# A change to a kernel

A Trainium2 kernel in Tile. Each change is traced through the code before it is run; then its result is given, and at the end why.

## The inputs

The reference program's inputs, by name, type and shape:

~~~text
x: float32 [128, 128, 256]
adj: float32 [128, 128, 128]
L0_gnn_w_se: float32 [3, 256]
L0_gnn_b_se: float32 [3]
L0_gnn_conv1_w: float32 [256, 256, 1]
L0_gnn_bn1_g: float32 [256]
L0_gnn_bn1_b: float32 [256]
L0_gnn_bn1_m: float32 [256]
L0_gnn_bn1_v: float32 [256]
L0_gnn_conv2_w: float32 [256, 256, 17]
L0_gnn_bn2_g: float32 [256]
L0_gnn_bn2_b: float32 [256]
L0_gnn_bn2_m: float32 [256]
L0_gnn_bn2_v: float32 [256]
L0_gnn_w_msg: float32 [256, 256]
L0_gnn_b_msg: float32 [256]
L0_gnn_w_ih: float32 [768, 512]
L0_gnn_b_ih: float32 [768]
L0_gnn_w_hh: float32 [768, 256]
L0_gnn_b_hh: float32 [768]
L1_gnn_W1: float32 [5, 256, 512]
L1_gnn_b1: float32 [5, 512]
L1_gnn_W2: float32 [5, 512, 256]
L1_gnn_b2: float32 [5, 256]
L1_gnn_fusion_w: float32 [5]
~~~

## The kernel

This version passes the check below. Parts that the changes do not touch are left out, as marked.

~~~python
from contextlib import ExitStack
import numpy as np
import concourse.bass as bass
import concourse.tile as tile
from concourse import mybir
from concourse._compat import with_exitstack
FP = mybir.dt.float32
AF = mybir.ActivationFunctionType
ALU = mybir.AluOpType
PSUM = bass.MemoryType.PSUM
DRAM = bass.MemoryType.DRAM
B, N, D = 128, 128, 256
TAPS, PAD = 17, 8
HID = 512
EPS = 1e-5
P = 128
GB = 4
NQ = B // GB
F = 48
OB = F - TAPS + 1
NB = N // OB
BG = P // NB
BQ = BG // GB
NBAT = B // BG
NF = F // 2 - 1
HB = NB // 2 * F
SB = 16
QS = SB // GB
NBLK = B // SB
GROUPS = [list(range(25)), list(range(9)), [0, 9, 10, 11, 12, 13, 14],
          [6, 7, 8, 12, 13, 14], [3, 4, 5, 9, 10, 11]]
NG = len(GROUPS)
SIZES = [len(g) for g in GROUPS]
OFFS = [sum(SIZES[:i]) for i in range(NG)]
NR = sum(SIZES)
NN = 25
RP = 64
WIDE = 32
def _runs():
    out = []
    for g, nodes in enumerate(GROUPS):
        i = 0
        while i < len(nodes):
            j = i
            while j + 1 < len(nodes) and nodes[j + 1] == nodes[j] + 1:
                j += 1
            out.append((OFFS[g] + i, nodes[i], j - i + 1))
            i = j + 1
    return out
# ... lines 50 to 118 left out
    at, o = {}, 0
    for name, a in parts.items():
        at[name] = (o, o + a.shape[1])
        o += a.shape[1]
    return np.concatenate(list(parts.values()), 1).astype(np.float32), at
CONSTS, CAT = _constants()
CFIRST = CAT["tap"][1]
VECS = [("bn1_g", 2), ("bn1_b", 2), ("bn1_m", 2), ("bn1_v", 2), ("bn2_g", 2), ("bn2_b", 2),
# ... lines 127 to 131 left out
NVEC = _o
class Lane:
    def __init__(self, programs, ahead=1, weight=1.0):
        self.waiting, self.ahead, self.weight = list(programs), ahead, weight
        self.running = []
        self.done = 0.0
    def fill(self, now):
        while self.waiting and len(self.running) < self.ahead:
            self.running.append([self.waiting.pop(0), now])
        return bool(self.running)
    def first(self):
        return min(self.running, key=lambda r: r[1])
class Order:
    def __init__(self):
        self.now = 0.0
    def run(self, *lanes, until=None):
        for lane in lanes:
            lane.done = 0.0
        while True:
            live = [lane for lane in lanes if lane.fill(self.now)]
            if not live or (until is not None and until not in live):
                return
            live.sort(key=lambda lane: lane.done / lane.weight)
            picks = [(lane, lane.first()) for lane in live]
            lane, r = next((p for p in picks if p[1][1] <= self.now),
                           min(picks, key=lambda p: p[1][1]))
            self.now = max(self.now, r[1])
            step = next(r[0], None)
            if step is None:
                lane.running.remove(r)
                continue
            self.now += step[0]
            lane.done += step[0]
            r[1] = self.now + step[1]
@with_exitstack
def kernel_body(ctx: ExitStack, tc: tile.TileContext, x, adj, consts, vecs, w_se, conv1_w,
# ... lines 168 to 170 left out
    dr = ctx.enter_context(tc.tile_pool(name="dr", bufs=1, space=DRAM))
    cp = ctx.enter_context(tc.tile_pool(name="cp", bufs=1))
    wp = ctx.enter_context(tc.tile_pool(name="wp", bufs=1))
    f2 = ctx.enter_context(tc.tile_pool(name="f2", bufs=2))
    pgat = ctx.enter_context(tc.tile_pool(name="pgat", bufs=3, space=PSUM))
    ptmp = ctx.enter_context(tc.tile_pool(name="ptmp", bufs=5, space=PSUM))
    hTd = [dr.tile([P, 2, 512], FP, name=f"hTd{q}") for q in range(NQ)]
    wfd = dr.tile([F, D, D], FP, name="wfd")
    xmd = [dr.tile([P, 2, 512], FP, name=f"xmd{q}") for q in range(BQ)]
    yd = [dr.tile([P, F, D], FP, name=f"yd{b}") for b in range(NBAT)]
    x1d = [dr.tile([SB, WIDE, D], FP, name=f"x1d{b}") for b in range(NBLK)]
    cst = cp.tile([P, CONSTS.shape[1]], FP, name="cst")
    nc.scalar.dma_start(out=cst[:, :CFIRST], in_=consts[:, :CFIRST])
    vec = cp.tile([P, NVEC], FP, name="vec")
    nc.scalar.dma_start(out=vec, in_=vecs)
    def c(name):
        a, b = CAT[name]
        return cst[:, a:b]
    def v(name, i=None):
        a, b = VAT[name]
        return vec[:, a:b] if i is None else vec[:, a + i:a + i + 1]
    ident = c("ident")
    fwd, inv = c("fwd"), c("inv")
    def weight(pool, src, shape, pattern, name, eng, **kw):
        t = pool.tile(shape, FP, name=name)
        eng.dma_start(out=t, in_=src.rearrange(pattern, p=P, **kw))
        return t
    c1w = wp.tile([P, 2, D], FP, name="c1w")
    wse = wp.tile([P, 2, 67], FP, name="wse")
    wmsg = wp.tile([P, 2, D], FP, name="wmsg")
    bmsg = cp.tile([P, D], FP, name="bmsg")
    def load_late():
        nc.sync.dma_start(out=wse, in_=w_se.rearrange("(k p) o -> p k o", p=P))
        nc.sync.dma_start(out=cst[:, CFIRST:], in_=consts[:, CFIRST:])
        nc.sync.dma_start(out=wmsg, in_=w_msg.rearrange("(k p) o -> p k o", p=P))
        nc.sync.dma_start(out=bmsg, in_=b_msg.partition_broadcast(P))
    scl, sft = {}, {}
    brz = cp.tile([P, 4], FP, name="brz")
    brow = cp.tile([P, D], FP, name="brow")
    wse9 = wp.tile([P, 2, WIDE], FP, name="wse9")
    embb = cp.tile([P, 4], FP, name="embb")
    emb = c("emb")
    def moments(src, tag):
        st = f2.tile([P, 4, 6], FP, tag=tag + "st", name="st")
        mv = f2.tile([P, 4, 2], FP, tag=tag + "mv", name="mv")
        rs = f2.tile([P, 4], FP, tag=tag + "rs", name="rs")
        for t in range(4):
            nc.vector.bn_stats(st[:, t], src[:, t])
            nc.vector.bn_aggr(mv[:, t], st[:, t])
        nc.vector.tensor_scalar(rs, mv[:, :, 1], EPS, None, op0=ALU.add)
        nc.gpsimd.tensor_tensor(rs, rs, c("mhalf")[:, :4], ALU.pow)
        return mv, rs
    def normalize(dst, src, mv, rs):
        for t in range(4):
            nc.vector.tensor_scalar(dst[:, t], src[:, t], mv[:, t, 0:1], rs[:, t:t + 1],
                                    op0=ALU.subtract, op1=ALU.mult)
    def fold():
        s = cp.tile([P, 4], FP, name="s_bn")
        t = cp.tile([P, 4], FP, name="t_bn")
# ... lines 230 to 238 left out
        prow = ptmp.tile([P, 4, P], FP, tag="tmp", name="prow")
        wide = tw.tile([P, 4, P], FP, tag="wide", name="wide", bufs=1)
# ... lines 241 to 252 left out
        for slot, (i, k) in ((0, (0, 0)), (1, (0, 1)), (3, (1, 1)), (4, (1, 0))):
# ... lines 254 to 267 left out
    def fold_embedding():
        nc.vector.memset(wse9, 0.0)
        for role in range(3):
            nc.vector.tensor_copy(wse9[:, :, 3 * role:3 * role + 3], wse[:, :, :3])
        pbs = ptmp.tile([P, 512], FP, tag="tmp", name="pbs")
        nc.tensor.matmul(pbs[:, :1], c("sel"), v("b_se"), start=True, stop=True)
        bse = cp.tile([P, 1], FP, name="bse")
        nc.vector.tensor_copy(bse, pbs[:, :1])
        nc.vector.scalar_tensor_tensor(embb, emb[:, 4:8], bse, emb[:, 8:12],
                                       op0=ALU.mult, op1=ALU.add)
        yield 1.5, 0.0
    lab = ExitStack()
    ab = lab.enter_context(tc.tile_pool(name="ab", bufs=2, side="right"))
    xf = lab.enter_context(tc.tile_pool(name="xf", bufs=1, side="right"))
    LATE = {}
    X = xf.tile([P, 2, F, P], FP, name="X")
    XA, MOM, LOADED = {}, {}, set()
    A_DONE, B_DONE, G_DONE, C_DONE = set(), set(), {-1}, set()
    def load_x(t, q):
        for j in range(GB):
            nc.sync.dma_start(out=t[j * WIDE:(j + 1) * WIDE],
                              in_=x[q * GB + j].rearrange("(t n) c -> n t c", n=WIDE))
    def load_xa(q):
        LOADED.add(q)
        XA[q] = ab.tile([P, 4, D], FP, tag="xa", name=f"xa{q}")
        load_x(XA[q], q)
    def stage_a(q):
        while q // BQ and q // BQ - 1 not in B_DONE:
            yield 0.0, 1.0
        for n in range(q, min(q + 2, NQ)):
            if n not in LOADED:
                load_xa(n)
        if q not in MOM:
            MOM[q] = moments(XA[q], "a")
            normalize(XA[q], XA[q], *MOM[q])
            yield 0.0, 6.0
        xn = XA.pop(q)
        nxt = q + 1 if (q + 1) % BQ else None
        hT = ab.tile([P, 2, 512], FP, tag="hTa", name=f"hTa{q}", bufs=1)
        for cc in range(2):
            ph = ptmp.tile([P, 4, GB, WIDE], FP, tag="tmp", name=f"ph{q}_{cc}")
            for t in range(4):
                nc.tensor.transpose(ph[:, t].rearrange("p j n -> p (j n)"),
                                    xn[:, t, cc * P:(cc + 1) * P], ident)
            nc.scalar.activation(
                hT[:, cc].rearrange("p (j t n) -> p t j n", j=GB, t=4), ph, AF.Relu)
        yield 0.9, 1.5
        if q + 2 < NQ:
            load_xa(q + 2)
        nc.gpsimd.dma_start(out=hTd[q], in_=hT)
        h1 = ab.tile([P, GB, D], FP, tag="h1", name=f"h1{q}", bufs=1)
        for h in range(2):
            pc = ptmp.tile([P, 2, D], FP, tag="tmp", name=f"pc{q}_{h}")
            for i in range(2):
                for k in range(2):
                    nc.tensor.matmul(pc[:, i], hT[:, k, (2 * h + i) * N:(2 * h + i + 1) * N],
                                     c1w[:, k], start=(k == 0), stop=(k == 1))
            s = slice(2 * h, 2 * h + 2)
            nc.vector.tensor_tensor(h1[:, s], pc, brow[:, None, :].to_broadcast([P, 2, D]),
                                    ALU.add)
            nc.scalar.activation(h1[:, s], h1[:, s], AF.Relu)
            if h and nxt:
                MOM[nxt] = moments(XA[nxt], "a")
            yield 1.75, 1.6 * h
        for h in range(2):
            for k in range(2):
                pf = ptmp.tile([P, 2, D], FP, tag="tmp", name=f"pf{q}_{k}_{h}")
                for i in range(2):
                    nc.tensor.matmul(pf[:, i, :F * NB], h1[:, 2 * h + i, k * P:(k + 1) * P],
                                     fwd, start=True, stop=True)
                g0 = (q % BQ * GB + 2 * h) * NB
                dst = X[:, k, :, g0:g0 + 2 * NB].rearrange("p f (g b) -> p f g b", b=NB)
                src = pf[:, :, :F * NB].rearrange("p g (f b) -> p f g b", b=NB)
                if (k, h) == (0, 0):
                    nc.vector.tensor_copy(dst, src)
                else:
                    nc.scalar.activation(dst, src, AF.Copy)
            if h and nxt:
                normalize(XA[nxt], XA[nxt], *MOM[nxt])
            yield 1.3, 1.5 * h
        A_DONE.add(q)
    mid = ExitStack()
    tw = mid.enter_context(tc.tile_pool(name="tw", bufs=2))
    wts = []
    def load_taps(n, *engines):
        wt = tw.tile([P, 16, D], FP, tag="wt", name=f"wt{n}", bufs=4)
        src = conv2_w.rearrange("(r n i) t o -> n t r i o", r=4, n=4)[n]
        for r in range(4):
            engines[r % len(engines)].dma_start(out=wt[32 * r:32 * r + 16], in_=src[:16, r])
        engines[0].dma_start(out=wt[16::32], in_=src[16])
        wts.append(wt)
    def tap_weights():
        yield 0.0, 0.0
        for n in range(4):
# ... lines 362 to 364 left out
            for m in range(8):
                if m % 4 == 0:
                    ws = tw.tile([P, 2, 8, D], FP, tag="ws", name=f"ws{n}_{m}")
                pws = [ptmp.tile([P, 2, D], FP, tag="tmp", name=f"pw{n}_{m}_{h}")
# ... lines 369 to 383 left out
        wg = ctx.enter_context(tc.tile_pool(name="wg", bufs=1, reuse_waits="tile"))
        LATE["wrz"] = wg.tile([P, 7, 3, D], FP, name="wrz")
        LATE["wn"] = wg.tile([P, 7, 2, P], FP, name="wn")
        LATE["whn"] = wg.tile([P, 2, D], FP, name="whn")
        LATE["io"] = ctx.enter_context(tc.tile_pool(name="io", bufs=2, reuse_waits="tile"))
        LATE["fr"] = ctx.enter_context(tc.tile_pool(name="fr", bufs=1, reuse_waits="tile"))
        LATE["xf"] = lab.enter_context(
            tc.tile_pool(name="xw", bufs=3, side="right", reuse_waits="tile"))
    def stage_b(bat):
        while not all(q in A_DONE for q in range(bat * BQ, (bat + 1) * BQ)):
            yield 0.0, 0.5
        while "xf" not in LATE:
            yield 0.0, 0.5
        if bat == 0:
            yield 0.0, 12.0
        WF, xf = {}, LATE["xf"]
        def load_w(f):
            w = WF[f] = xf.tile([P, 2, 3, D], FP, tag="wf", name=f"wf{bat}_{f}")
            for k in range(2):
                nc.sync.dma_start(out=w[:, k, :2], in_=wfd[f::NF + 1, k * P:(k + 1) * P]
                                  .rearrange("s p o -> p s o"))
        XS = {}
        def add(f):
            XS[f] = xf.tile([P, 2, P], FP, tag="xs", name=f"xs{bat}_{f}", bufs=2)
            nc.gpsimd.tensor_tensor(XS[f], X[:, :, 2 * f], X[:, :, 2 * f + 1], ALU.add)
            nc.gpsimd.tensor_tensor(WF[f][:, :, 2], WF[f][:, :, 0], WF[f][:, :, 1], ALU.add)
        def product(ps, xk, f, s):
            for k in range(2):
                nc.tensor.matmul(ps, xk(k), WF[f][:, k, s], start=(k == 0), stop=(k == 1))
        for f in range(2):
            load_w(f)
        yield 0.0, 4.0
        late = None
        for f in range(NF + 1):
            if f + 2 <= NF:
                load_w(f + 2)
            if f < NF:
                add(f + 1)
            y = xf.tile([P, 2, D], FP, tag="y", name=f"y{bat}_{f}")
            pa = ptmp.tile([P, 2, D], FP, tag="tmp", name=f"pa{bat}_{f}")
            for s in range(2):
                product(pa[:, s], lambda k: X[:, k, 2 * f + s], f, s)
            if f == 0:
                nc.vector.tensor_copy(y, pa)
            else:
                pac = xf.tile([P, 2, D], FP, tag="pac", name=f"pac{bat}_{f}", bufs=2)
                nc.scalar.activation(pac, pa, AF.Copy)
                pb = ptmp.tile([P, D], FP, tag="tmp", name=f"pb{bat}_{f}")
                xs = XS.pop(f)
                product(pb, lambda k: xs[:, k], f, 2)
                nc.vector.tensor_sub(y[:, 0], pac[:, 0], pac[:, 1])
                nc.vector.tensor_add(pac[:, 0], pac[:, 0], pac[:, 1])
                nc.vector.tensor_sub(y[:, 1], pb, pac[:, 0])
            WF.pop(f)
            if late is not None:
                nc.gpsimd.dma_start(out=yd[bat][:, 2 * f - 2:2 * f], in_=late)
            late = y
            yield 1.7 if f == 0 else 2.6, 1.0
        nc.gpsimd.dma_start(out=yd[bat][:, F - 2:F], in_=late)
        B_DONE.add(bat)
    IN, IN2, X1, N_DONE = {}, {}, {}, set()
    def load_n(q):
        hT = LATE["io"].tile([P, 2, 512], FP, tag="hT", name=f"hT{q}")
        nc.sync.dma_start(out=hT, in_=hTd[q])
        ad = LATE["io"].tile([P, GB, N], FP, tag="adj", name=f"adj{q}")
        nc.sync.dma_start(out=ad, in_=adj[q * GB:(q + 1) * GB].rearrange("b n m -> n b m"))
        return hT, ad
    TH = {}
    def sums(name, q, x):
        t = LATE["fr"].tile([P, 4, D], FP, tag=name, name=f"{name}{q}")
        nc.vector.tensor_sub(t[:, 0], x[:, 0, D:], x[:, 0, :D])
        nc.vector.tensor_sub(t[:, 1], x[:, 1, D:], t[:, 0])
        nc.vector.tensor_sub(t[:, 2], x[:, 1, D:], x[:, 0, D:])
        nc.vector.tensor_sub(t[:, 3], t[:, 1], x[:, 1, :D])
        return t
    def load_yt(q, h):
        if q < NQ and q // BQ in B_DONE:
            IN2[q, h] = LATE["io"].tile([HB, GB, D], FP, tag="yt", name=f"yt{q}_{h}")
            x0 = (q % BQ * 2 + h) * GB
            nc.sync.dma_start(
                out=IN2[q, h],
                in_=yd[q // BQ].rearrange("(x b) f c -> (b f) x c", b=NB // 2)[:, x0:x0 + GB])
    def neighbours(q, hT, ad, xm):
        pse = ptmp.tile([P, 512], FP, tag="tmp", name=f"pse{q}")
# ... lines 468 to 471 left out
        ef = LATE["fr"].tile([P, 4, N], FP, tag="ef", name=f"ef{q}")
        for i in range(4):
            if i % 2 == 0:
                nc.vector.tensor_scalar(ef[:, i], pse[:, :N], emb[:, i:i + 1], embb[:, i:i + 1],
                                        op0=ALU.mult, op1=ALU.add)
            else:
                nc.scalar.activation(ef[:, i], pse[:, :N], AF.Identity, scale=emb[:, i:i + 1],
                                     bias=embb[:, i:i + 1])
        lr = LATE["fr"].tile([P, 2, N], FP, tag="lr", name=f"lr{q}")
# ... lines 481 to 483 left out
        for h in range(2):
            pm = ptmp.tile([P, 2, D], FP, tag="tmp", name=f"pm{q}_{h}")
            for i in range(2):
                j = 2 * h + i
                for k in range(2):
                    nc.tensor.matmul(pm[:, i], hT[:, k, j * N:(j + 1) * N], wmsg[:, k],
                                     start=(k == 0), stop=(k == 1))
            msg = LATE["fr"].tile([P, 2, D], FP, tag=f"msg{h}", name=f"msg{q}_{h}")
            nc.vector.tensor_tensor(msg, pm, bmsg[:, None, :].to_broadcast([P, 2, D]), ALU.add)
            nc.scalar.activation(msg, msg, AF.Relu)
            msgs.append(msg)
            yield 1.75, 0.0
        pds = [ptmp.tile([P, 2, N], FP, tag="tmp", name=f"pd{q}_{j}") for j in range(GB)]
        aT = LATE["fr"].tile([P, GB, N], FP, tag="aT", name=f"aT{q}")
        for j in range(GB):
            rows = slice(j * WIDE, (j + 1) * WIDE)
            nc.tensor.matmul(pds[j][:, 0], lr[rows, 0], lr[rows, 1], start=True, stop=True)
        for j in range(GB):
            nc.tensor.transpose(pds[j][:, 1], ad[:, j], ident)
        for j in range(GB):
            nc.scalar.activation(aT[:, j], pds[j][:, 0], AF.Exp)
            nc.vector.tensor_mul(aT[:, j], aT[:, j], pds[j][:, 1])
        yield 0.9, 3.0
        for h in range(2):
            px = ptmp.tile([P, 2, 2, N], FP, tag="tmp", name=f"px{q}_{h}")
            for i in range(2):
                for dc in range(2):
                    nc.tensor.matmul(px[:, dc, i], msgs[h][:, i, dc * P:(dc + 1) * P],
                                     aT[:, 2 * h + i], start=True, stop=True)
            nc.vector.tensor_copy(xm[:, :, h * 256:(h + 1) * 256],
                                  px.rearrange("p d i n -> p d (i n)"))
            yield 0.9, 0.0
    def early(q):
        while q not in A_DONE:
            yield 0.0, 0.5
        if q not in IN:
            IN[q] = load_n(q)
            yield 0.0, 6.0
        hT, ad = IN.pop(q)
        if q + 1 < BQ and q + 1 in A_DONE:
            IN[q + 1] = load_n(q + 1)
        xm = LATE["fr"].tile([P, 2, 512], FP, tag="xnmp", name=f"xnmp{q}", bufs=2)
        yield from neighbours(q, hT, ad, xm)
        nc.gpsimd.dma_start(out=xmd[q], in_=xm)
    def stage_n(q):
        if q < BQ:
            hT = LATE["io"].tile([P, 2, 512], FP, tag="hT", name=f"hT{q}")
            nc.sync.dma_start(out=hT, in_=hTd[q])
            xm = LATE["fr"].tile([P, 2, 512], FP, tag="xnmp", name=f"xms{q}", bufs=2)
            nc.sync.dma_start(out=xm, in_=xmd[q])
            yield 0.0, 4.0
        else:
            while q not in A_DONE:
                yield 0.0, 1.0
            hT, ad = load_n(q)
            yield 0.0, 4.0
            xm = LATE["fr"].tile([P, 2, 512], FP, tag="xnmp", name=f"xnmp{q}", bufs=2)
            yield from neighbours(q, hT, ad, xm)
        IN[q] = hT, xm
    def stage_c(q):
        while not (q - 1 in G_DONE and q in IN):
            yield 0.0, 0.5
        hT, xm = IN.pop(q)
        while q // BQ not in B_DONE:
            yield 0.0, 1.0
        if (q, 0) not in IN2:
            load_yt(q, 0)
            load_yt(q, 1)
            yield 0.0, 6.0
        fr = LATE["fr"]
        th = TH.pop(q) if q in TH else sums("th", q, hT)
        xc = fr.tile([P, 2, 512], FP, tag="xc", name=f"xc{q}")
        for h in range(2):
            yt = IN2.pop((q, h))
            s = slice(h * D, (h + 1) * D)
            pc = ptmp.tile([P, 2, D], FP, tag="tmp", name=f"pi{q}_{h}")
            for co in range(2):
                for a in range(GB):
                    nc.tensor.matmul(pc[:, co, a * 64:(a + 1) * 64], yt[:, a, co * P:(co + 1) * P],
                                     inv[:HB], start=True, stop=True)
            for co in range(2):
                nc.vector.scalar_tensor_tensor(xc[:, co, s], pc[:, co], scl["bn2"][:, co:co + 1],
# ... lines 566 to 571 left out
        def factor(i, x, t):
            return ((x[:, 0, :D], x[:, 1, :D], x[:, 1, D:])[i] if i < 3
                    else t[:, (3, 0, 1, 2)[i - 3]])
        def part(ps, w, i, xs, first, last):
            n = [(m, o) for m in range(w.shape[3] // P) for o in xs]
            for j, (m, (k, x, t)) in enumerate(n):
                nc.tensor.matmul(ps[:, m], w[:, i, k, m * P:(m + 1) * P], factor(i, x, t),
                                 start=first and j == 0, stop=last and j == len(n) - 1)
        def product(w, i, xs):
            ps = bank(w, i)
            part(ps, w, i, xs, True, True)
            return ps
        def bank(w, i):
            return pgat.tile([P, w.shape[3] // P, D], FP, tag="gat", name=f"p{w.shape[3]}{q}_{i}")
        def sigmoid(dst, src, b):
            for m in range(2):
                nc.scalar.activation(dst[:, m], src[:, m], AF.Sigmoid, bias=brz[:, b + m:b + m + 1])
        xs = [(0, hT, None), (2, xm, None), (1, xc, None)]
        r = fr.tile([P, 2, 512], FP, tag="r", name=f"r{q}")
        u2 = fr.tile([P, 2, D], FP, tag="u2", name=f"u2{q}")
        u3 = fr.tile([P, 2, D], FP, tag="u3", name=f"u3{q}")
        r1, r2 = r[:, :, :D], r[:, :, D:]
        ps = [bank(wrz, i) for i in range(2)]
        for i in range(2):
            part(ps[i], wrz, i, xs[:2], True, False)
            yield 1.75, 0.0
        for i in range(2):
            part(ps[i], wrz, i, xs[2:], False, True)
        nc.scalar.activation(u2, ps[0], AF.Copy)
        nc.vector.tensor_tensor(r1, u2, ps[1], ALU.add)
        sigmoid(r1, r1, 0)
        tm = sums("tm", q, xm)
        yield 1.75, 0.0
        nc.scalar.activation(r2, product(wrz, 2, xs), AF.Copy)
        tcs = sums("tc", q, xc)
        yield 2.6, 0.0
# ... lines 608 to 614 left out
        yield 2.6, 0.0
        while q and q - 1 not in C_DONE:
            yield 0.0, 0.5
        z = fr.tile([P, 2, 512], FP, tag="z", name=f"z{q}")
# ... lines 619 to 623 left out
        xt = LATE["io"].tile([P, 4, D], FP, tag="xt", name=f"xt{q}", bufs=1)
# ... lines 625 to 628 left out
        for dc in range(2):
            pg = pgat.tile([P, 512], FP, tag="gat", name=f"pg{q}_{dc}")
            for k in range(2):
                nc.tensor.matmul(pg, whn[:, k, dc * P:(dc + 1) * P], hT[:, k],
                                 start=(k == 0), stop=(k == 1))
            nc.vector.scalar_tensor_tensor(r[:, dc], pg, v("b_hh", 4 + dc), r[:, dc],
                                           op0=ALU.add, op1=ALU.mult)
            if dc and q + 1 in IN:
                TH[q + 1] = sums("th", q + 1, IN[q + 1][0])
            yield 1.75, 0.0
        xs = [(1, xm, tm), (0, xc, tcs)]
        u2 = fr.tile([P, 2, D], FP, tag="u2", name=f"v2{q}")
        u3 = fr.tile([P, 1, D], FP, tag="u3", name=f"v3{q}")
        v1, v2 = u2[:, 0:1], u2[:, 1:2]
        r11, r12, r21, r22 = r[:, 0:1, :D], r[:, 0:1, D:], r[:, 1:2, :D], r[:, 1:2, D:]
        nc.scalar.activation(v1, product(wn, 0, xs), AF.Copy)
        yield 0.87, 0.2
        nc.vector.tensor_tensor(v2, v1, product(wn, 5, xs), ALU.add)
# ... lines 647 to 662 left out
        for dc in (1, 0):
            nc.scalar.activation(r[:, dc], r[:, dc], AF.Tanh, bias=v("b_ih", 4 + dc))
            d = fr.tile([P, 512], FP, tag=f"u{2 + dc}", name=f"d{q}_{dc}")
            nc.gpsimd.tensor_sub(d, hT[:, dc], r[:, dc])
            nc.gpsimd.tensor_mul(d, d, z[:, dc])
            pat = "p (j t n) -> p t j n"
            nc.gpsimd.tensor_add(z[:, dc].rearrange("p (t j n) -> p t j n", t=4, j=GB),
                                 d.rearrange(pat, j=GB, t=4),
                                 r[:, dc].rearrange(pat, j=GB, t=4))
        G_DONE.add(q)
        yield 0.87, 9.0
        direct = X1.get(q // QS)
        for h in range(2):
            po = ptmp.tile([P, 2, D], FP, tag="tmp", name=f"po{q}_{h}")
            for i in range(2):
                t = 2 * h + i
                for dc in (1, 0):
                    nc.tensor.transpose(po[:, i, dc * P:(dc + 1) * P],
                                        z[:, dc, t * P:(t + 1) * P], ident)
            if h == 0 and direct is not None:
                nc.vector.tensor_add(direct[:, q % QS], xt[:, 0], po[:, 0])
                nc.vector.tensor_add(xt[:, 1], xt[:, 1], po[:, 1])
            else:
                nc.vector.tensor_add(xt[:, 2 * h:2 * h + 2], xt[:, 2 * h:2 * h + 2], po)
        yield 0.9, 1.5
        for j in range(GB):
            rows = xt[j * WIDE:(j + 1) * WIDE]
            g = q * GB + j
            if direct is None:
                nc.gpsimd.dma_start(out=x1d[g // SB][g % SB], in_=rows[:, 0])
            nc.gpsimd.dma_start(out=out[g, WIDE:].rearrange("(t n) c -> n t c", n=WIDE),
                                in_=rows[:, 1:4])
        C_DONE.add(q)
    S, B1_DONE, P_DONE, Y_DONE = {}, set(), set(), set()
    def setup_1():
        while NBAT - 1 not in B_DONE:
            yield 0.0, 1.0
        lab.close()
        pool = S["pool"] = ctx.enter_context(
            tc.tile_pool(name="l1", bufs=1, side="right", reuse_waits="tile"))
        S["pool2"] = ctx.enter_context(
            tc.tile_pool(name="l2", bufs=2, side="right", reuse_waits="tile"))
        b2s = pool.tile([NG, D], FP, name="b2s")
        nc.sync.dma_start(out=b2s, in_=b2)
        fus = pool.tile([P, NG], FP, name="fus")
        nc.sync.dma_start(out=fus, in_=fusion_w.partition_broadcast(P))
        for n in range(2):
            load_w1(n)
        S["w2"] = weight(pool, W2, [P, 5, 4, D], "g (k p) o -> p g k o", "w2", nc.sync)
        S["ac"] = [pool.tile([P, SB // 2, RP], FP, name=f"ac{i}") for i in range(2)]
        r4 = S["r4"] = [pool.tile([P, QS, GB, NR], FP, name=f"r4{i}") for i in range(2)]
        S["yz"] = pool.tile([P, 2, SB, RP], FP, name="yz")
        S["b1"] = pool.tile([NN, SB, RP], FP, name="b1")
        for t in (*r4, S["yz"], S["b1"]):
            nc.gpsimd.memset(t, 0.0)
        yield 0.0, 12.0
        fmx = pool.tile([P, 1], FP, name="fmx")
        nc.vector.reduce_max(fmx, fus, axis=mybir.AxisListType.X)
        nc.vector.tensor_scalar(fus, fus, fmx, None, op0=ALU.subtract)
        nc.scalar.activation(fus, fus, AF.Exp)
        fsm = pool.tile([P, 1], FP, name="fsm")
        nc.vector.reduce_sum(fsm, fus, axis=mybir.AxisListType.X)
        nc.vector.reciprocal(fsm, fsm)
        nc.vector.tensor_scalar(fus, fus, fsm, None, op0=ALU.mult)
        nc.vector.tensor_mul(fus, fus, c("grp"))
        wrow = pool.tile([P, 1], FP, name="wrow")
        nc.vector.reduce_sum(wrow, fus, axis=mybir.AxisListType.X)
        s2w = S["s2w"] = pool.tile([P, 2 * WIDE], FP, name="s2w")
        nc.vector.tensor_scalar(s2w, c("s2"), wrow, None, op0=ALU.mult)
        b2row = S["b2row"] = pool.tile([P, D], FP, name="b2row")
        pb2 = ptmp.tile([P, 512], FP, tag="tmp", name="pb2")
        nc.tensor.matmul(pb2[:, :D], c("grpt")[:NG], b2s, start=True, stop=True)
        nc.vector.tensor_copy(b2row, pb2[:, :D])
        last = NBLK - 1
        X1[last] = S["pool2"].tile([P, QS, D], FP, tag="x1l", name=f"x1_{last}", bufs=1)
        P_DONE.add(-1)
        B1_DONE.add(-1)
        Y_DONE.add(-1)
        yield 0.5, 0.0
    def load_w1(n):
        if n < NBLK * NG:
            S["w1", n] = S["pool"].tile([P, 2, HID], FP, tag="w1", name=f"w1_{n}", bufs=2)
            nc.sync.dma_start(out=S["w1", n], in_=W1[n % NG].rearrange("(k p) o -> p k o", p=P))
    def rows_of_x(blk, wait=True):
        ready = all(q in C_DONE for q in range(blk * QS, (blk + 1) * QS))
        if blk in S or not (wait or ready and blk - 1 in Y_DONE):
            return
        while not (all(q in C_DONE for q in range(blk * QS, (blk + 1) * QS))
                   and blk - 1 in Y_DONE):
            yield 0.0, 0.5
        if blk not in X1:
            load_x1(blk)
            yield 0.0, 6.0
        pool2 = S["pool2"]
        x1h = S[blk] = pool2.tile([P, QS, D], FP, tag="x1h", name=f"x1h{blk}", bufs=1)
        normalize(x1h, X1[blk], *moments(X1[blk], "b"))
        nc.gpsimd.tensor_scalar(x1h, x1h, 0.0, None, op0=ALU.max)
        yield 0.0, 8.0 if wait else 0.0
    def load_x1(blk):
        X1[blk] = S["pool2"].tile([P, QS, D], FP, tag="x1", name=f"x1_{blk}")
        for j in range(GB):
            nc.sync.dma_start(out=X1[blk][j * WIDE:(j + 1) * WIDE],
                              in_=x1d[blk].rearrange("(q j) n c -> j n q c", j=GB)[j])
    def prepare(blk):
        while not (blk - 1 in P_DONE and blk - 2 in {-2, *B1_DONE}):
            yield 0.0, 1.0
        pool, pool2, b1 = S["pool"], S["pool2"], S["b1"]
        ac, r4 = S["ac"][blk % 2], S["r4"][blk % 2]
        aj = pool2.tile([NN, SB, NN], FP, tag="aj", name=f"aj{blk}")
        nc.sync.dma_start(out=aj, in_=adj[blk * SB:(blk + 1) * SB, :NN, :NN]
                          .rearrange("b n m -> n b m"))
        if blk not in X1 and all(q in C_DONE for q in range(blk * QS, (blk + 1) * QS)):
            load_x1(blk)
        yield 0.0, 4.0
        for r, n, w in _runs():
            nc.gpsimd.tensor_tensor(b1[:, :, r:r + w], aj[:, :, n:n + w],
                                    ident[:NN, None, n:n + w].to_broadcast([NN, SB, w]),
                                    ALU.add)
        dg = pool2.tile([NN, SB, NG], FP, tag="dg", name=f"dg{blk}")
        for g in range(NG):
            nc.vector.reduce_sum(dg[:, :, g], b1[:, :, OFFS[g]:OFFS[g] + SIZES[g]],
                                 axis=mybir.AxisListType.X)
        yield 0.0, 7.0
        pa = ptmp.tile([P, SB // 2, RP], FP, tag="tmp", name=f"pa{blk}")
        for p in range(SB // 2):
            nc.tensor.matmul(pa[:, p], b1[:, 2 * p:2 * p + 2, :].rearrange("n s r -> n (s r)"),
                             c("et")[:NN, :RP], start=True, stop=True)
        nc.vector.tensor_mul(ac, pa, c("same")[:, None, :].to_broadcast([P, SB // 2, RP]))
        pdg = ptmp.tile([P, SB // 2, 2, NG], FP, tag="tmp", name=f"pdg{blk}")
        nc.tensor.matmul(pdg.rearrange("p a s g -> p (a s g)"), c("et")[:NN],
                         dg.rearrange("n b g -> n (b g)"), start=True, stop=True)
        dsel = pool.tile([P, SB // 2, 2 * NG], FP, tag="dsel", name=f"dsel{blk}")
        nc.vector.tensor_mul(dsel, pdg.rearrange("p a s g -> p a (s g)"),
                             c("sgrp")[:, None, :].to_broadcast([P, SB // 2, 2 * NG]))
        dm = pool.tile([P, SB // 2], FP, tag="dm", name=f"dm{blk}")
        zo = pool.tile([P, SB // 2], FP, tag="zo", name=f"zo{blk}")
        nc.vector.reduce_sum(dm, dsel, axis=mybir.AxisListType.X)
        nc.vector.tensor_scalar(zo, dm, 0.0, None, op0=ALU.is_equal)
        nc.vector.tensor_add(dm, zo, dm)
        nc.gpsimd.tensor_tensor(dm, dm, c("mhalf"), ALU.pow)
        nc.gpsimd.tensor_mul(zo, zo, dm)
        nc.gpsimd.tensor_sub(dm, dm, zo)
        yield 2.0, 3.0
        yield from rows_of_x(blk, wait=False)
        dd = pool.tile([P, SB // 2, RP], FP, tag="dd", name=f"dd{blk}")
        nc.vector.tensor_mul(dd, c("diag")[:, None, :].to_broadcast([P, SB // 2, RP]),
                             dm[:, :, None].to_broadcast([P, SB // 2, RP]))
        nc.vector.tensor_mul(ac, ac, dm[:, :, None].to_broadcast([P, SB // 2, RP]))
        yield 0.0, 3.0
        pg = ptmp.tile([P, SB // 2, RP], FP, tag="tmp", name=f"pg{blk}")
        nc.tensor.matmul(pg, c("ones2"), dd, start=True, stop=True)
        nc.vector.tensor_mul(ac, ac, pg)
        yield 0.9, 2.0
        pr4 = ptmp.tile([P, QS, 2, RP], FP, tag="tmp", name=f"pr4{blk}")
        nc.tensor.matmul(pr4.rearrange("p q a r -> p (q a) r"), c("e4"), ac,
                         start=True, stop=True)
        for j in range(GB):
            s = slice(j * WIDE, (j + 1) * WIDE)
            nc.vector.tensor_copy(r4[s, :, j, :], pr4[s, :, j // 2, :NR])
        yield 0.9, 0.0
        yield from rows_of_x(blk)
        P_DONE.add(blk)
    def block(blk):
        while not (blk in P_DONE and blk - 1 in B1_DONE):
            yield 0.0, 0.5
        pool, yz, b2row, s2w = S["pool"], S["yz"], S["b2row"], S["s2w"]
        w2, ac, r4 = S["w2"], S["ac"][blk % 2], S["r4"][blk % 2]
        x1, x1h = X1.pop(blk), S.pop(blk)
        for q in range(QS):
            py = ptmp.tile([P, 2, GB, NR], FP, tag="tmp", name=f"py{blk}_{q}")
            for cc in range(2):
                nc.tensor.matmul(py[:, cc], x1h[:, q, cc * P:(cc + 1) * P],
                                 r4[:, q].rearrange("p j r -> p (j r)"), start=True, stop=True)
            nc.vector.tensor_copy(yz[:, 0, q * GB:(q + 1) * GB, :NR], py[:, 0])
            nc.scalar.activation(yz[:, 1, q * GB:(q + 1) * GB, :NR], py[:, 1], AF.Copy)
            yield 0.75, 0.0 if q < QS - 1 else 1.5
        Y_DONE.add(blk)
        hs = {}
        def first(g):
            n, o = SIZES[g], OFFS[g]
            w1 = S.pop(("w1", blk * NG + g))
            hh = hs[g] = pool.tile([P, 4, SB, n], FP, tag="hh0" if g == 0 else "hh",
                                   name=f"hh{blk}_{g}", bufs=1 if g == 0 else 2)
            for m in range(4):
                ph = ptmp.tile([P, SB, n], FP, tag="tmp", name=f"ph1{blk}_{g}_{m}")
                for k in range(2):
                    nc.tensor.matmul(ph, w1[:, k, m * P:(m + 1) * P],
                                     yz[:, k, :, o:o + n], start=(k == 0), stop=(k == 1))
                nc.scalar.activation(hh[:, m], ph, AF.Relu, bias=v("b1", g * 4 + m))
        def second(g):
            n, o = SIZES[g], OFFS[g]
            for cc in range(2):
                pz = ptmp.tile([P, SB, n], FP, tag="tmp", name=f"pz1{blk}_{g}_{cc}")
                for m in range(4):
                    nc.tensor.matmul(pz, w2[:, g, m, cc * P:(cc + 1) * P], hs[g][:, m],
                                     start=(m == 0), stop=(m == 3))
                nc.vector.tensor_copy(yz[:, cc, :, o:o + n], pz)
        for g in range(NG + 1):
            if g < NG:
                first(g)
                yield 5.5 if g == 0 else 1.95, 0.0
            if g:
                second(g - 1)
                yield 5.5 if g == 1 else 1.95, 0.0 if g < NG else 1.0
            if g < NG:
                load_w1(blk * NG + g + 2)
        zts = {}
        def turn(q):
            pz = ptmp.tile([P, 2, D], FP, tag="tmp", name=f"pzt{blk}_{q}")
            for a in range(2):
                for cc in range(2):
                    b0 = q * GB + 2 * a
                    nc.tensor.transpose(
                        pz[:, a, cc * P:(cc + 1) * P],
                        yz[:, cc, b0:b0 + 2, :].rearrange("p s r -> p (s r)"), ident)
            zt = zts[q] = pool.tile([P, 2, D], FP, tag="zt", name=f"zt{blk}_{q}", bufs=3)
            nc.scalar.activation(zt, pz, AF.Copy)
        def gather(q):
            zt = zts[q]
            pg2 = ptmp.tile([P, 2, D], FP, tag="tmp", name=f"pg2{blk}_{q}")
            for a in range(2):
                for s in range(2):
                    rows = slice(s * RP, (s + 1) * RP)
                    nc.tensor.matmul(pg2[rows, a], ac[rows, 2 * q + a], zt[rows, a],
                                     start=True, stop=True)
            nc.vector.tensor_tensor(zt, pg2, b2row[:, None, :].to_broadcast([P, 2, D]), ALU.add)
            nc.scalar.activation(zt, zt, AF.Relu)
        def fuse(q):
            zt = zts.pop(q)
            pf = ptmp.tile([P, D], FP, tag="tmp", name=f"pfu{blk}_{q}")
            for a in range(2):
                nc.tensor.matmul(pf[a * 2 * WIDE:(a + 1) * 2 * WIDE], s2w, zt[:, a],
                                 start=True, stop=True)
            nc.vector.tensor_add(x1[:, q], x1[:, q], pf)
        for what, q in ((turn, 0), (turn, 1), (turn, 2), (gather, 0), (gather, 1), (fuse, 0),
                        (turn, 3), (gather, 2), (fuse, 1), (gather, 3), (fuse, 2), (fuse, 3)):
            what(q)
            if (what, q) == (gather, QS - 1):
                B1_DONE.add(blk)
            yield {turn: 0.45, gather: 0.9, fuse: 0.5}[what], 0.5
        for j in range(GB):
            nc.gpsimd.dma_start(
                out=out[blk * SB:(blk + 1) * SB, :WIDE].rearrange("(q j) n c -> j n q c", j=GB)[j],
                in_=x1[j * WIDE:(j + 1) * WIDE])
    order = Order()
    load_xa(0)
    load_taps(0, nc.sync, nc.gpsimd, nc.scalar)
    nc.scalar.dma_start(out=c1w, in_=conv1_w.rearrange("(k p) o -> p k o", p=P))
    load_xa(1)
    fold()
    load_taps(1, nc.sync, nc.gpsimd)
    load_taps(2, nc.sync, nc.gpsimd)
    begin = Lane([stage_a(q) for q in range(BQ)], weight=1.5)
    beside = Lane([tap_weights(), fold_embedding()] + [early(q) for q in range(BQ)])
    order.run(begin, beside, until=begin)
    beside.waiting.insert(-5, fold_gates())
    order.run(Lane([stage_b(0)]), beside)
    first, second = [], [setup_1()]
    for bat in range(1, NBAT):
        first += [stage_a(q) for q in range(bat * BQ, (bat + 1) * BQ)] + [stage_b(bat)]
    for blk in range(NBLK):
        second += [prepare(blk), block(blk)]
    groups = Lane([stage(q) for q in range(NQ) for stage in (stage_n, stage_c)], ahead=2)
    side = Lane(first, weight=0.5)
    order.run(groups, side, until=side)
    order.run(groups, Lane(second, ahead=2, weight=0.4))
def _columns(a):
    return a.reshape(-1, P).T
def kernel(**inputs):
    import concourse.bacc as _bacc
    from concourse.bass_utils import run_bass_kernel_spmd as _run
    i0 = {k[len("L0_gnn_"):]: np.asarray(a) for k, a in inputs.items() if k.startswith("L0_gnn_")}
    i1 = {k[len("L1_gnn_"):]: np.asarray(a) for k, a in inputs.items() if k.startswith("L1_gnn_")}
    w_se = np.zeros((D, 67), np.float32)
    vecs = np.zeros((P, NVEC), np.float32)
    for n, _ in VECS:
        a, b = VAT[n]
        if n == "b_se":
            for k in (0, 32, 64):
                vecs[k:k + 3, a] = i0[n]
                w_se[:, k:k + 3] = i0["w_se"].T
        else:
            vecs[:, a:b] = _columns((i0[n] if n in i0 else i1[n]).reshape(-1))
    arrays = {
        "x": np.asarray(inputs["x"]), "adj": np.asarray(inputs["adj"]), "consts": CONSTS,
        "vecs": vecs, "w_se": w_se, "conv1_w": i0["conv1_w"][:, :, 0].T,
        "conv2_w": i0["conv2_w"].transpose(1, 2, 0), "w_msg": i0["w_msg"].T, "b_msg": i0["b_msg"],
        "w_ih": i0["w_ih"].T, "w_hh": i0["w_hh"].T, "W1": i1["W1"], "W2": i1["W2"],
        "b2": i1["b2"], "fusion_w": i1["fusion_w"],
    }
    arrays = {f"in_{k}": np.ascontiguousarray(a) for k, a in arrays.items()}
    nc = _bacc.Bacc("TRN2", target_bir_lowering=False, num_devices=1)
    args = [nc.dram_tensor(k, a.shape, mybir.dt.from_np(a.dtype), kind="ExternalInput").ap()
            for k, a in arrays.items()]
    args.append(nc.dram_tensor("out", (B, N, D), FP, kind="ExternalOutput").ap())
    with tile.TileContext(nc) as tc:
        kernel_body(tc, *args)
    r = _run(nc, [arrays], core_ids=[0])
    return r.results[0]["out"]
~~~

## The check

Each version is built for the chip and then run in the instruction-level simulator with its race detector on. The run must end, and the outputs must be finite and agree with the reference within bounds. A version can fail by a data race, a semaphore race, a deadlock, NaN or inf, wrong values, a read of memory that it has not written, or a refusal by the build. The simulator fills memory that was never written with NaN and refuses most reads of bytes that still belong to an earlier tile. Tile gives a tile its slot at its first write; tiles of one tag take their slots in the order in which the code first writes them, while other ready work may be reordered; a deadlock over slots is found when the kernel is built.

## Change 1, to the kernel above

~~~diff
--- before.py
+++ after.py
@@ -693,7 +693,7 @@
             nc.gpsimd.dma_start(out=out[g, WIDE:].rearrange("(t n) c -> n t c", n=WIDE),
                                 in_=rows[:, 1:4])
         C_DONE.add(q)
-    S, B1_DONE, P_DONE, Y_DONE = {}, set(), set(), set()
+    S, B1_DONE, F_DONE, P_DONE, Y_DONE = {}, set(), set(), set(), set()
     def setup_1():
         while NBAT - 1 not in B_DONE:
             yield 0.0, 1.0
@@ -708,10 +708,10 @@
         nc.sync.dma_start(out=fus, in_=fusion_w.partition_broadcast(P))
         for n in range(2):
             load_w1(n)
-        S["w2"] = weight(pool, W2, [P, 5, 4, D], "g (k p) o -> p g k o", "w2", nc.sync)
-        S["ac"] = [pool.tile([P, SB // 2, RP], FP, name=f"ac{i}") for i in range(2)]
+            load_w2(n)
+        S["ac"] = [pool.tile([P, SB // 2, RP], FP, name=f"ac{i}") for i in range(3)]
         r4 = S["r4"] = [pool.tile([P, QS, GB, NR], FP, name=f"r4{i}") for i in range(2)]
-        S["yz"] = pool.tile([P, 2, SB, RP], FP, name="yz")
+        S["yz"] = pool.tile([P, 2, 2 * SB, RP], FP, name="yz")
         S["b1"] = pool.tile([NN, SB, RP], FP, name="b1")
         for t in (*r4, S["yz"], S["b1"]):
             nc.gpsimd.memset(t, 0.0)
@@ -740,15 +740,17 @@
         Y_DONE.add(-1)
         yield 0.5, 0.0
     def load_w1(n):
-        if n < NBLK * NG:
+        if n < NBLK // 2 * NG:
             S["w1", n] = S["pool"].tile([P, 2, HID], FP, tag="w1", name=f"w1_{n}", bufs=2)
             nc.sync.dma_start(out=S["w1", n], in_=W1[n % NG].rearrange("(k p) o -> p k o", p=P))
+    def load_w2(n):
+        if n < NBLK // 2 * NG:
+            S["w2", n] = S["pool"].tile([P, 4, D], FP, tag="w2", name=f"w2_{n}", bufs=2)
+            nc.sync.dma_start(out=S["w2", n], in_=W2[n % NG].rearrange("(k p) o -> p k o", p=P))
     def rows_of_x(blk, wait=True):
-        ready = all(q in C_DONE for q in range(blk * QS, (blk + 1) * QS))
-        if blk in S or not (wait or ready and blk - 1 in Y_DONE):
+        if blk in S or not (wait or x1_there(blk) and blk - 1 in Y_DONE):
             return
-        while not (all(q in C_DONE for q in range(blk * QS, (blk + 1) * QS))
-                   and blk - 1 in Y_DONE):
+        while not (x1_there(blk) and blk - 1 in Y_DONE):
             yield 0.0, 0.5
         if blk not in X1:
             load_x1(blk)
@@ -758,20 +760,24 @@
         normalize(x1h, X1[blk], *moments(X1[blk], "b"))
         nc.gpsimd.tensor_scalar(x1h, x1h, 0.0, None, op0=ALU.max)
         yield 0.0, 8.0 if wait else 0.0
+    def x1_there(blk):
+        return (all(q in C_DONE for q in range(blk * QS, (blk + 1) * QS))
+                and blk - 2 in {-2, -1, *F_DONE})
     def load_x1(blk):
         X1[blk] = S["pool2"].tile([P, QS, D], FP, tag="x1", name=f"x1_{blk}")
         for j in range(GB):
             nc.sync.dma_start(out=X1[blk][j * WIDE:(j + 1) * WIDE],
                               in_=x1d[blk].rearrange("(q j) n c -> j n q c", j=GB)[j])
     def prepare(blk):
-        while not (blk - 1 in P_DONE and blk - 2 in {-2, *B1_DONE}):
+        while not (blk - 1 in P_DONE and blk - 2 in {-2, *Y_DONE}
+                   and blk - 3 in {-3, -2, *B1_DONE}):
             yield 0.0, 1.0
         pool, pool2, b1 = S["pool"], S["pool2"], S["b1"]
-        ac, r4 = S["ac"][blk % 2], S["r4"][blk % 2]
+        ac, r4 = S["ac"][blk % 3], S["r4"][blk % 2]
         aj = pool2.tile([NN, SB, NN], FP, tag="aj", name=f"aj{blk}")
         nc.sync.dma_start(out=aj, in_=adj[blk * SB:(blk + 1) * SB, :NN, :NN]
                           .rearrange("b n m -> n b m"))
-        if blk not in X1 and all(q in C_DONE for q in range(blk * QS, (blk + 1) * QS)):
+        if blk not in X1 and x1_there(blk):
             load_x1(blk)
         yield 0.0, 4.0
         for r, n, w in _runs():
@@ -822,88 +828,112 @@
         yield 0.9, 0.0
         yield from rows_of_x(blk)
         P_DONE.add(blk)
-    def block(blk):
-        while not (blk in P_DONE and blk - 1 in B1_DONE):
+    def blocks(sb):
+        pair = (2 * sb, 2 * sb + 1)
+        while not (pair[0] in P_DONE and pair[0] - 1 in B1_DONE):
             yield 0.0, 0.5
         pool, yz, b2row, s2w = S["pool"], S["yz"], S["b2row"], S["s2w"]
-        w2, ac, r4 = S["w2"], S["ac"][blk % 2], S["r4"][blk % 2]
-        x1, x1h = X1.pop(blk), S.pop(blk)
-        for q in range(QS):
-            py = ptmp.tile([P, 2, GB, NR], FP, tag="tmp", name=f"py{blk}_{q}")
-            for cc in range(2):
-                nc.tensor.matmul(py[:, cc], x1h[:, q, cc * P:(cc + 1) * P],
-                                 r4[:, q].rearrange("p j r -> p (j r)"), start=True, stop=True)
-            nc.vector.tensor_copy(yz[:, 0, q * GB:(q + 1) * GB, :NR], py[:, 0])
-            nc.scalar.activation(yz[:, 1, q * GB:(q + 1) * GB, :NR], py[:, 1], AF.Copy)
-            yield 0.75, 0.0 if q < QS - 1 else 1.5
-        Y_DONE.add(blk)
         hs = {}
-        def first(g):
+        def aggregate(blk):
+            while blk not in P_DONE:
+                yield 0.0, 0.5
+            x1h, r4 = S.pop(blk), S["r4"][blk % 2]
+            for q in range(QS):
+                b0 = blk % 2 * SB + q * GB
+                py = ptmp.tile([P, 2, GB, NR], FP, tag="tmp", name=f"py{blk}_{q}")
+                for cc in range(2):
+                    nc.tensor.matmul(py[:, cc], x1h[:, q, cc * P:(cc + 1) * P],
+                                     r4[:, q].rearrange("p j r -> p (j r)"), start=True, stop=True)
+                nc.vector.tensor_copy(yz[:, 0, b0:b0 + GB, :NR], py[:, 0])
+                nc.scalar.activation(yz[:, 1, b0:b0 + GB, :NR], py[:, 1], AF.Copy)
+                yield 0.75, 0.0 if q < QS - 1 else 1.5
+            Y_DONE.add(blk)
+        def first(g, half=None):
             n, o = SIZES[g], OFFS[g]
-            w1 = S.pop(("w1", blk * NG + g))
-            hh = hs[g] = pool.tile([P, 4, SB, n], FP, tag="hh0" if g == 0 else "hh",
-                                   name=f"hh{blk}_{g}", bufs=1 if g == 0 else 2)
+            bs = slice(0, 2 * SB) if half is None else slice(half * SB, (half + 1) * SB)
+            nb = bs.stop - bs.start
+            w1 = S["w1", sb * NG + g]
+            hh = hs[g] = pool.tile([P, 4, nb, n], FP, tag="hh0" if g == 0 else "hh",
+                                   name=f"hh{sb}_{g}_{half}", bufs=1 if g == 0 else 2)
             for m in range(4):
-                ph = ptmp.tile([P, SB, n], FP, tag="tmp", name=f"ph1{blk}_{g}_{m}")
+                ph = ptmp.tile([P, nb, n], FP, tag="tmp", name=f"ph1{sb}_{g}_{m}_{half}")
                 for k in range(2):
                     nc.tensor.matmul(ph, w1[:, k, m * P:(m + 1) * P],
-                                     yz[:, k, :, o:o + n], start=(k == 0), stop=(k == 1))
+                                     yz[:, k, bs, o:o + n], start=(k == 0), stop=(k == 1))
                 nc.scalar.activation(hh[:, m], ph, AF.Relu, bias=v("b1", g * 4 + m))
-        def second(g):
+            if half != 0:
+                load_w1(sb * NG + g + 2)
+            return 0.0137 * nb * n, 0.0
+        def second(g, half=None):
             n, o = SIZES[g], OFFS[g]
+            bs = slice(0, 2 * SB) if half is None else slice(half * SB, (half + 1) * SB)
+            w2 = S["w2", sb * NG + g]
             for cc in range(2):
-                pz = ptmp.tile([P, SB, n], FP, tag="tmp", name=f"pz1{blk}_{g}_{cc}")
+                pz = ptmp.tile([P, bs.stop - bs.start, n], FP, tag="tmp",
+                               name=f"pz1{sb}_{g}_{cc}_{half}")
                 for m in range(4):
-                    nc.tensor.matmul(pz, w2[:, g, m, cc * P:(cc + 1) * P], hs[g][:, m],
+                    nc.tensor.matmul(pz, w2[:, m, cc * P:(cc + 1) * P], hs[g][:, m],
                                      start=(m == 0), stop=(m == 3))
-                nc.vector.tensor_copy(yz[:, cc, :, o:o + n], pz)
-        for g in range(NG + 1):
-            if g < NG:
-                first(g)
-                yield 5.5 if g == 0 else 1.95, 0.0
-            if g:
-                second(g - 1)
-                yield 5.5 if g == 1 else 1.95, 0.0 if g < NG else 1.0
-            if g < NG:
-                load_w1(blk * NG + g + 2)
+                nc.vector.tensor_copy(yz[:, cc, bs, o:o + n], pz)
+            if half != 0:
+                load_w2(sb * NG + g + 2)
+            return 0.0137 * (bs.stop - bs.start) * n, 0.0
+        yield from aggregate(pair[0])
+        yield first(0, 0)
+        yield from aggregate(pair[1])
+        yield second(0, 0)
+        yield first(0, 1)
+        yield first(1)
+        yield second(0, 1)
+        for g in range(2, NG):
+            yield first(g)
+            yield second(g - 1)
+        yield second(NG - 1)[0], 1.0
         zts = {}
         def turn(q):
-            pz = ptmp.tile([P, 2, D], FP, tag="tmp", name=f"pzt{blk}_{q}")
+            pz = ptmp.tile([P, 2, D], FP, tag="tmp", name=f"pzt{sb}_{q}")
             for a in range(2):
                 for cc in range(2):
                     b0 = q * GB + 2 * a
                     nc.tensor.transpose(
                         pz[:, a, cc * P:(cc + 1) * P],
                         yz[:, cc, b0:b0 + 2, :].rearrange("p s r -> p (s r)"), ident)
-            zt = zts[q] = pool.tile([P, 2, D], FP, tag="zt", name=f"zt{blk}_{q}", bufs=3)
+            zt = zts[q] = pool.tile([P, 2, D], FP, tag="zt", name=f"zt{sb}_{q}", bufs=3)
             nc.scalar.activation(zt, pz, AF.Copy)
         def gather(q):
-            zt = zts[q]
-            pg2 = ptmp.tile([P, 2, D], FP, tag="tmp", name=f"pg2{blk}_{q}")
+            zt, ac = zts[q], S["ac"][pair[q // QS] % 3]
+            pg2 = ptmp.tile([P, 2, D], FP, tag="tmp", name=f"pg2{sb}_{q}")
             for a in range(2):
                 for s in range(2):
                     rows = slice(s * RP, (s + 1) * RP)
-                    nc.tensor.matmul(pg2[rows, a], ac[rows, 2 * q + a], zt[rows, a],
+                    nc.tensor.matmul(pg2[rows, a], ac[rows, 2 * (q % QS) + a], zt[rows, a],
                                      start=True, stop=True)
             nc.vector.tensor_tensor(zt, pg2, b2row[:, None, :].to_broadcast([P, 2, D]), ALU.add)
             nc.scalar.activation(zt, zt, AF.Relu)
+            if q % QS == QS - 1:
+                B1_DONE.add(pair[q // QS])
         def fuse(q):
-            zt = zts.pop(q)
-            pf = ptmp.tile([P, D], FP, tag="tmp", name=f"pfu{blk}_{q}")
+            zt, blk = zts.pop(q), pair[q // QS]
+            x1 = X1[blk]
+            pf = ptmp.tile([P, D], FP, tag="tmp", name=f"pfu{sb}_{q}")
             for a in range(2):
                 nc.tensor.matmul(pf[a * 2 * WIDE:(a + 1) * 2 * WIDE], s2w, zt[:, a],
                                  start=True, stop=True)
-            nc.vector.tensor_add(x1[:, q], x1[:, q], pf)
-        for what, q in ((turn, 0), (turn, 1), (turn, 2), (gather, 0), (gather, 1), (fuse, 0),
-                        (turn, 3), (gather, 2), (fuse, 1), (gather, 3), (fuse, 2), (fuse, 3)):
+            nc.vector.tensor_add(x1[:, q % QS], x1[:, q % QS], pf)
+            if q % QS == QS - 1:
+                for j in range(GB):
+                    nc.gpsimd.dma_start(
+                        out=out[blk * SB:(blk + 1) * SB, :WIDE]
+                        .rearrange("(q j) n c -> j n q c", j=GB)[j],
+                        in_=X1[blk][j * WIDE:(j + 1) * WIDE])
+                del X1[blk]
+                F_DONE.add(blk)
+        steps = [(turn, 0), (turn, 1), (turn, 2), (gather, 0)]
+        for q in range(1, 2 * QS):
+            steps += [(gather, q), (fuse, q - 1)] + [(turn, q + 2)] * (q + 2 < 2 * QS)
+        for what, q in steps + [(fuse, 2 * QS - 1)]:
             what(q)
-            if (what, q) == (gather, QS - 1):
-                B1_DONE.add(blk)
             yield {turn: 0.45, gather: 0.9, fuse: 0.5}[what], 0.5
-        for j in range(GB):
-            nc.gpsimd.dma_start(
-                out=out[blk * SB:(blk + 1) * SB, :WIDE].rearrange("(q j) n c -> j n q c", j=GB)[j],
-                in_=x1[j * WIDE:(j + 1) * WIDE])
     order = Order()
     load_xa(0)
     load_taps(0, nc.sync, nc.gpsimd, nc.scalar)
@@ -920,8 +950,8 @@
     first, second = [], [setup_1()]
     for bat in range(1, NBAT):
         first += [stage_a(q) for q in range(bat * BQ, (bat + 1) * BQ)] + [stage_b(bat)]
-    for blk in range(NBLK):
-        second += [prepare(blk), block(blk)]
+    for sb in range(NBLK // 2):
+        second += [prepare(2 * sb), prepare(2 * sb + 1), blocks(sb)]
     groups = Lane([stage(q) for q in range(NQ) for stage in (stage_n, stage_c)], ahead=2)
     side = Lane(first, weight=0.5)
     order.run(groups, side, until=side)
~~~

### Trace

1. The hunks, in order.
- `F_DONE` is added.
- `setup_1`: the resident `w2` (20480 B per partition) becomes streamed `load_w2`. `ac` goes from 2 to 3 tiles, `yz` to `[P, 2, 32, 64]`.
- `load_w1` bound becomes 20. `load_w2` is new, tag `w2`, `bufs=2`, `[P, 4, 256]`.
- `rows_of_x` and new `x1_there`: an `x1` load also needs `blk - 2` in `F_DONE`.
- `prepare`: gates on `Y_DONE[blk-2]` and `B1_DONE[blk-3]`, uses `ac[blk % 3]`.
- `block` becomes `blocks(sb)` over two blocks. It touches `yz` halves, tags `hh0`, `hh`, `zt`, PSUM tag `tmp`, `X1`, and the store to `out`, now inside `fuse`.
- The lane list becomes prepare, prepare, blocks.

2. Can the Python lane, with `ahead=2`, spin for ever?
- `setup_1` adds -1 to `P_DONE`, `B1_DONE` and `Y_DONE`, so `prepare(0)` passes (-1, -2, -3). Its `rows_of_x(0)` needs `C_DONE` 0..3, which the `groups` lane supplies without waiting on this lane.
- `prepare(1)` passes once 0 is in `P_DONE`, and `blocks(0)` takes the freed place. `rows_of_x(1)` waits for `0 in Y_DONE`, which `aggregate(0)` adds. `aggregate(1)` then waits for `P_DONE[1]`, which follows.
- `prepare(2)` enters beside `blocks(0)`. It needs P 1, Y 0, B1 -1, and its rows need F 0 and Y 1; Y 0, Y 1 and F 0 come from `blocks(0)`.
- `prepare(3)` needs P 2, Y 1, B1 0, and its rows need F 1 and Y 2. `blocks(0)` ends without outside waits, `blocks(1)` enters with P 2 and B1 1 set, and `aggregate(2)` gives Y 2.
- Last pair: `prepare(7)` needs F 5 from `blocks(2)` and Y 6 from `blocks(3)`. Every gate is opened by a program that is running or finished.

3. Is `ac` or `r4` overwritten before its readers are traced? These are fixed tiles, so traced order decides the values. `ac[blk % 3]` was last used by block `blk - 3`, read in `gather`. `B1_DONE.add(pair[q // QS])` follows that block's last gather, and `prepare` gates on it. While pair (2,3) holds `ac[2]` and `ac[0]`, `prepare(4)` writes `ac[1]` after B1 1. `r4[blk % 2]` is read only in `aggregate`, and `blk - 2 in {-2, *Y_DONE}` comes after those reads. Both gates cover their tile.

4. Slots of `w1` and `w2`, two each.
- Setup loads 0 and 1 of both.
- `first(0, 0)` loads nothing, because `if half != 0` is false. `first(0, 1)` finishes the reads of `w1_0` and then loads 2. `first(1)` loads 3, and so on until `first(4)` loads 6.
- `None != 0` is true, so whole-pair calls do load. The next pair needs n = 5 and 6, and both are loaded.
- `second` follows the same pattern: `second(0, 1)` loads 2, `second(4)` loads 6.
- For sb = 3, n = 20 and 21 are dropped by the bound, and the last use is 19.
- Each new tile is written after the final read of the tile two back. For their slots, the DMAs on `nc.sync` therefore wait on matmuls traced earlier.
- `W2[n % NG]` with `(k p) o -> p k o` gives `[128, 4, 256]`, the old `w2[:, g]`. With n = 5·sb + g, `n % 5` is g.

5. Slots `hh0` (1) and `hh` (2). The order is `first(0,0)`, `second(0,0)`, `first(0,1)`, so the single slot is read out before its second tile is written. `second(0, 1)` reads `hs[0]`, now half 1, and writes `bs` = 16:32. For `hh`: first 1, first 2, second 1, first 3, second 2, first 4, second 3, second 4. At most two are live at any point.

6. `yz` contents. SIZES are 25, 9, 7, 6, 6, OFFS are 0, 25, 34, 41, 47, and NR = 53.
- `aggregate` writes rows `blk % 2 * 16 + 4q`, columns :53. `first(0, 0)` reads rows 0:16 only, after `aggregate(pair[0])`. Whole-pair reads start at `first(1)`, after both aggregates.
- `second(g)` overwrites only columns `o:o + n`, already consumed by `first(g)` for those rows.
- Columns 53:64, which `turn` reads, come from `nc.gpsimd.memset(t, 0.0)` over the whole enlarged `S["yz"]`.
- `turn(7)` reads rows 28..31, inside 32.
- The next pair starts after `pair[0] - 1 in B1_DONE`, which is after gather 7 and so after every turn.

7. PSUM sizes. `ph` and `pz` hold 16·25 = 400 floats for group 0 and 32·9 = 288 at most otherwise, under the 512 columns per matmul output that the Trainium skill gives in "PSUM — Partial Sum Buffer". Each tile has one accumulation group opened by `start=(k == 0)` or `start=(m == 0)`. `py` is written by two single matmuls, then read by VectorE and ScalarE on one tile, a pair that Tile serializes. Each `tmp` tile is consumed before the next `yield`, so the five slots hold no tile whose reader is traced later than another program's step.

8. `zt`, three slots. The sequence is t0 t1 t2 g0, g1 f0 t3, g2 f1 t4, up to g5 f4 t7, then g6 f5, g7 f6, f7. Each turn q+2 follows fuse q-1, the last reader of the slot it takes. For q = 5, `pair[1]`'s `ac` is read at index `2 * 1 + a`, and `x1[:, 1]` of that block is updated, matching `yz` rows 20..23, local samples 4..7. The indices agree.

9. `x1`, two slots. A pair keeps both tiles until `fuse`. `load_x1(blk)` is reached only through `x1_there`, so it follows `F_DONE.add(blk - 2)`, which follows the four stores from that tile. Block 7 uses `x1l`, written by `stage_c` through `direct`. `X1.get(q // QS)` sees other blocks only after all their `C_DONE`, so `del X1[blk]` changes nothing there. `x1h` (`bufs=1`) is written after `blk - 1 in Y_DONE`. The removed final store carried no flag, and its replacement covers `out[blk * 16:..., :32]` for all eight blocks.

10. SBUF space per partition.
- Growth: `w2` -20480 + 8192, `ac` +2048, `yz` +8192, `hh` 2·(4608 - 2304) = +4608. `hh0` stays 6400. The net is +2560 B.
- `l1` was about 73920 B and becomes about 76480 B. `l2` is 20224 B, so the right side is about 96704 B. The earlier `ab`, `xf` and `xw` pools took 16384 + 49152 + 30720 = 96256 B, so the new peak is about 450 B higher.
- Printed left side: `wg` 30720, `io` 24576, `fr` 46080, `wp` about 4900, `f2` and small `cp` tiles about 3200, together about 109500 B.
- The Trainium skill, "SBUF — State Buffer", gives about 208 KiB usable. That leaves about 6800 B for `cst`.
- The width of `cst` is set in `_constants`, which is partly left out, so the total cannot be formed. The printed lines show no overflow.

11. Forecast. No certain fault was found. The gates, slot rotations and indices close on printed lines. The riskiest new access is the overwrite of `ac[blk % 3]` while a pair is still gathering, closed by `blk - 3 in {-3, -2, *B1_DONE}`. The `x1` reuse comes next, closed by `x1_there`. The remaining possible failure is a refusal for space from the roughly 450 B higher peak. The version is expected to pass.

Verdict before the run: it passes the check (chance of passing: 77 in 100).

### Result

The version passed the check.

## Why change 1 passed

A near version deadlocked:

~~~text
DeadlockException: Deadlock detected!
Tile yt25_0_11687 (needed by I-11688, InstDMACopy from kernel.py::463) is waiting for a slot of tag 'yt' of pool 'io' (bufs=2); all of that tag's slots are held by yt24_0_11334, yt24_1_11349.
Tile zt0_4_11558 (needed by I-11559, InstActivation from kernel.py::902) is waiting for a slot of tag 'zt' of pool 'l1' (bufs=3); all of that tag's slots are held by zt0_1_11472, zt0_2_11496, zt0_3_11522.
Tile pg20_2_11581 (needed by I-11582, InstMatmult from kernel.py::909) is waiting for a slot of tag 'tmp' of pool 'ptmp' (bufs=5); all of that tag's slots are held by pd24_0_11560, pd24_1_11561, pd24_2_11562, pd24_3_11563, pzt0_4_11553.
[cut]
~~~

From that version to this one:

~~~diff
--- before.py
+++ after.py
@@ -929,8 +929,7 @@
                 del X1[blk]
                 F_DONE.add(blk)
-        steps = [(turn, 0), (turn, 1)]
-        for q in range(2 * QS):
-            steps += [(turn, q + 2)] * (q + 2 < 2 * QS) + [(gather, q)]
-            steps += [(fuse, q - 1)] * (q > 0)
+        steps = [(turn, 0), (turn, 1), (turn, 2), (gather, 0)]
+        for q in range(1, 2 * QS):
+            steps += [(gather, q), (fuse, q - 1)] + [(turn, q + 2)] * (q + 2 < 2 * QS)
         for what, q in steps + [(fuse, 2 * QS - 1)]:
             what(q)
~~~

The fragile place is tag `zt` (`bufs=3`). `turn` first-writes a `zt` tile and only `fuse` frees it. The line that keeps it right is `steps += [(gather, q), (fuse, q - 1)] + [(turn, q + 2)] * (q + 2 < 2 * QS)`. It traces fuse q-1 before turn q+2, so at most three tiles are live.

Part of the deciding rule comes from the check and the message: tiles of one tag are first written in code order, and a write waits for a free slot.

The near version traced turn 4, gather 2, fuse 1. I-11559 waits for a `zt` slot held by `zt0_1`, `zt0_2` and `zt0_3`, while its source `pzt0_4` keeps a `tmp` slot. Freeing `zt0_1` needs the `pf` tile of fuse 1, which comes after `pg20_2` in `tmp` order. I-11582 finds all five slots held by `pzt0_4` and `pd24_0` to `pd24_3`. The cut message does not say what keeps the four `pd24` tiles. The wait of `yt25_0` is likely downstream.

`pds` also stands in the passing kernel, where the original order put `(fuse, 0)` before `(turn, 3)`, so no `pz` sat waiting on a later `fuse`. The near version deadlocked at build and gave no program. The simulator pass settles nothing about the chip (not run).

The trace in hindsight. The forecast was right. Step 8 decided it: each turn q+2 follows fuse q-1. The recount confirms NR = 53, net growth +2560 B, `l2` 20224 B and the earlier right side 96256 B.

Step 11 named `ac` as the riskiest access, while the near version's run points at the `zt` order.

Step 7's claim that each `tmp` tile is consumed before the next `yield` rested on left-out lines of `neighbours` and `tap_weights`, and it keeps slots moving only together with step 8. Step 2's claim about the `groups` lane rested on left-out lines of `stage_c`. Step 10's doubt over space, open because `_constants` is left out, is settled: the build accepted it.

To carry over. When a software pipeline over a tag with a fixed `bufs` is reordered or lengthened, write out the traced sequence and check that each new tile's first write comes after the last reader of the tile whose slot it takes. Check this above all where that reader needs a slot of a shared PSUM tag that the waiting write is holding.
